# A change to a kernel

A Trainium2 kernel in raw Bass. Each change is traced through the code before it is run; then its result is given, and at the end why.

## The kernel

This version passes the check below. Parts that the changes do not touch are left out, as marked.

~~~python
import math
from contextlib import ExitStack, contextmanager
import concourse.bass as bass
from concourse import mybir
F32 = mybir.dt.float32
BF16 = mybir.dt.bfloat16
F16 = mybir.dt.float16
I32 = mybir.dt.int32
U32 = mybir.dt.uint32
ALU = mybir.AluOpType
ACT = mybir.ActivationFunctionType
AX = mybir.AxisListType
B, HH, WW, C = 8, 16, 16, 192
T = HH * WW
P = 128
NT = B * T // P
TI = T // P
NH, HD = 12, 16
CH = C // 2
# ... lines 20 to 28 left out
SR = 96
# ... lines 30 to 33 left out
def free(ap, *dims):
    return bass.AP(tensor=ap.tensor, offset=ap.offset, ap=[list(ap.ap[0])] + [list(d) for d in dims])
def rows(ap, offset, *dims):
    return bass.AP(tensor=ap.tensor, offset=offset, ap=[list(d) for d in dims])
def wait_all(eng, steady, *waits):
    values = [value if isinstance(value, int) else eng.to_reg(value) for _, value in waits]
    eng.wait_ge(waits[0][0], 1)
    eng.wait_ge(steady, 1)
    for (sem, _), value in zip(waits, values):
        eng.wait_ge(sem, value)
EARLY = 2 * FF + MF * C + C + 16
class Stage:
    def __init__(self, nc, name):
        self.nc, self.name, self.ctx, self.used = nc, name, ExitStack(), []
# ... lines 48 to 50 left out
    def __exit__(self, *e):
        left = self.ctx.__exit__(*e)
        numbers = sorted(self.used)
        first = 0
        for k in range(1, len(numbers) + 1):
            if k == len(numbers) or numbers[k] != numbers[k - 1] + 1:
                self.nc.gpsimd.sem_clear(range(numbers[first], numbers[k - 1] + 1))
                first = k
        return left
    def sb(self, name, shape, dt=F32):
        return self.ctx.enter_context(self.nc.sbuf_tensor(f"{self.name}_{name}", shape, dt))
    def ps(self, name, shape=(P, 512), dt=F32):
        return self.ctx.enter_context(self.nc.psum_tensor(f"{self.name}_{name}", list(shape), dt))
    def sem(self, name):
        sem = self.ctx.enter_context(self.nc.semaphore(f"{self.name}_{name}"))
        self.used.append(sem.num)
        return sem
    def sems(self, names):
        return [self.sem(n) for n in names.split()]
    def block(self):
        return self.ctx.enter_context(self.nc.Block())
def carve(buf, **shapes):
    tiles, at = {}, 0
# ... lines 74 to 79 left out
class Early:
    def __init__(self, st, transfers):
        self.transfers = transfers
        self.early_in, = st.sems("early_in")
# ... lines 84 to 88 left out
class LnStats:
    def __init__(self, st, G, eps):
        self.nc, self.G, self.eps = st.nc, G, eps
        self.part = st.sb("stat_part", [P, 2, TI, 6])
        self.ve = st.sb("stat_ve", [P, 2, TI])
        self.exponent = st.sb("stat_exponent", [P, TI])
        self.parts_done, self.mv_done, self.pow_done, self.kept = st.sems("stat_parts stat_mv stat_pow stat_kept")
    def init(self, pool):
        pool.sem_inc(self.kept, 2)
        self.nc.gpsimd.memset(self.exponent[:, :], -0.5).then_inc(self.pow_done, 1)
    def vector(self, nc, dve, i, u, *ready):
        for sem, value in ready:
            dve.wait_ge(sem, value)
        dve.wait_ge(self.kept, i + 1)
        for t in range(TI):
            nc.vector.bn_stats(self.part[:, u, t, :], self.G["X"][:, TI * i + t, :]).then_inc(self.parts_done, 1)
        dve.wait_ge(self.parts_done, TI * (i + 1))
        for t in range(TI):
            nc.vector.bn_aggr(self.G["MV"][:, TI * i + t, :], self.part[:, u, t, :]).then_inc(self.mv_done, 1)
    def gpsimd(self, nc, pool, i, u):
        pool.wait_ge(self.mv_done, TI * (i + 1))
# ... lines 110 to 142 stand in the diff
        self.xn = st.sb("xn", [P, 2, TI, C])
        self.both = st.sb("xT", [CH, 2, 2 * T])
        self.xT = [self.both[:, :, u * T:(u + 1) * T] for u in range(2)]
        self.psT = [st.ps(f"psT{u}") for u in range(2)]
        self.normed, self.turned, self.xT_done, self.xT_free = st.sems("xn_done xn_turned xT_done xT_free")
    def vector(self, nc, dve, i, u):
        dve.wait_ge(self.turned, i + 1)
        for t in range(TI):
            k = TI * i + t
            nc.vector.tensor_scalar(self.xn[:, u, t, :], self.G["X"][:, bass.ds(k, 1), :].rearrange("p a c -> p (a c)"),
                                    self.G["MEAN"][:, bass.ds(k, 1)], self.G["RSTD"][:, bass.ds(k, 1)],
                                    ALU.subtract, ALU.mult).then_inc(self.normed, 1)
# ... lines 155 to 157 left out
        ps = self.psT[u][0:CH, :].rearrange("p (k n) -> p k n", k=2)
# ... lines 159 to 165 left out
        ps = self.psT[u][0:CH, :].rearrange("p (k n) -> p k n", k=2)
# ... lines 167 to 177 left out
def images(eng):
    with eng.Fori(0, B // 2) as pair:
        yield pair * 2
# ... lines 181 to 190 left out
class Pieces:
    def __init__(self, st, G, name, prt, dims, n=2, dmas=1, rests=()):
        self.G, self.n, self.unit = G, n, 16 * dmas
        self.p = [st.sb(f"{name}_p{u}", [prt, 3, *dims], BF16) for u in range(n)]
        self.r = [*rests, *(st.sb(f"{name}_r{u}", [prt, *dims]) for u in range(len(rests), n))]
        self.p0, self.rest, self.p1, self.p2 = st.sems(f"{name}_p0 {name}_rest {name}_p1 {name}_p2")
        self.out = [st.sem(f"{name}_out{u}") for u in range(n)]
# ... lines 198 to 200 left out
    def init(self, act):
        for u in range(self.n):
            act.sem_inc(self.out[u], self.unit)
# ... lines 204 to 206 left out
    def vector(self, nc, dve, src, i, u):
        dve.wait_ge(self.p0, i + 1)
        nc.vector.tensor_tensor(self.r[u][:], src, self.p[u][:, 0], ALU.subtract).then_inc(self.rest, 1)
    def second(self, nc, act, i, u):
        act.wait_ge(self.rest, i + 1)
        nc.scalar.activation(self.p[u][:, 1], self.r[u][:], ACT.Copy).then_inc(self.p1, 1)
    def gpsimd(self, nc, pool, i, u):
        pool.wait_ge(self.p1, i + 1)
        nc.gpsimd.tensor_tensor(self.p[u][:, 2], self.r[u][:], self.p[u][:, 1], ALU.subtract).then_inc(self.p2, 1)
# ... lines 216 to 227 left out
    return bass.AP(tensor=base.tensor, offset=base.offset, ap=[list(d) for d in dims])
# ... lines 229 to 244 left out
        stats = LnStats(st, G, 1e-6)
# ... lines 246 to 250 left out
        psV = [st.ps(f"psV{u}") for u in range(2)]
        loaded = [st.sem(f"loaded{i}") for i in range(B)]
        ident_in, w_in, b_in, vb_in, tables_in, taps_in, band_out, first_in, kb_in, kb_out = st.sems("ident_in w_in b_in vb_in tables_in taps_in band_out first_in kb_in kb_out")
        rev_mm, rev_done, q_mm, q_free, k_mm, k_free, v_mm, v_free, e_free = st.sems("rev_mm rev_done q_mm q_free k_mm k_free v_mm v_free e_free")
        kb_step, kf_free, v_init, rbd_done, ones_done, pads_done = st.sems("kb_step kf_free v_init rbd_done ones_done pads_done")
        ps = [psE, nm.psT[0], nm.psT[1], psQ, psK]
        full, emptied = [st.sem(f"full{c}") for c in range(5)], [st.sem(f"emptied{c}") for c in range(5)]
# ... lines 258 to 402 left out
            act.sem_inc(G["steady"], 1)
# ... lines 404 to 453 left out
            def norm(i):
                dve.wait_ge(stats.kept, i + 3)
                nm.vector(nc, dve, i, i % 2)
# ... lines 457 to 517 left out
        NP, NK = B // 2, B // 2 * HG
        W2 = 2 * T
# ... lines 520 to 528 left out
        sums = [st.sb(f"sums{k}", [P, W2]) for k in range(2)]
        inv = [st.sb(f"inv{k}", [P, 4, GQ]) for k in range(2)]
# ... lines 531 to 533 left out
        V = G["VA"]
        stats = LnStats(st, G, stats_eps)
        psS, psST, psO = [st.ps(f"psS{b}") for b in range(2)], [st.ps(f"psST{b}") for b in range(2)], [st.ps(f"psO{b}") for b in range(2)]
        psA, psB = st.ps("psA"), st.ps("psB")
# ... lines 538 to 743 left out
            def residual(p, a):
                ps = (psA, psB)[a]
                dve.wait_ge(y_full, 2 * p + a + 1)
                X = G["X"][:, TI * (2 * p + a):TI * (2 * p + a + 1), :]
                nc.vector.tensor_tensor(X, ps[:, 0:TI * C].rearrange("p (t c) -> p t c", t=TI), X, ALU.add).then_inc(x_added, 1)
# ... lines 749 to 770 left out
        NP, NK = B // 2, B // 2 * HG
        W2 = 2 * T
        ring, lead, J = 4, 6, 3
        first = G["first"]
# ... lines 775 to 782 left out
        sums = [st.sb(f"sums{k}", [P, W2]) for k in range(2)]
        inv = [st.sb(f"inv{k}", [P, 4, GQ]) for k in range(2)]
# ... lines 785 to 788 left out
        stats = LnStats(st, G, stats_eps)
        psS, psST, psO = [st.ps(f"psS{b}") for b in range(2)], [st.ps(f"psST{b}") for b in range(2)], [st.ps(f"psO{b}") for b in range(2)]
        psA, psB = st.ps("psA"), st.ps("psB")
# ... lines 792 to 794 left out
        o_turned, ot_done, y_full, x_added, w_in, ident_done, ones_done = st.sems("o_turned ot_done y_full x_added w_in ident_done ones_done")
        rest_in, zeroed, x_biased = st.sems("rest_in zeroed x_biased")
# ... lines 797 to 853 left out
                        nc.gpsimd.tensor_tensor(G["X"][:, :, :], G["X"][:, :, :], free(G["pb"][:, 0:1], [0, NT], [1, C]), ALU.add).then_inc(x_biased, 1)
# ... lines 855 to 1057 left out
            def residual(p, a):
                if p == 0 and a == 0:
                    dve.wait_ge(x_biased, 1)
                ps = (psA, psB)[a]
                dve.wait_ge(y_full, 2 * p + a + 1)
                X = G["X"][:, TI * (2 * p + a):TI * (2 * p + a + 1), :]
                nc.vector.tensor_tensor(X, ps[:, 0:TI * C].rearrange("p (t c) -> p t c", t=TI), X, ALU.add).then_inc(x_added, 1)
# ... lines 1065 to 1081 left out
def l0_mlp(nc, G, w):
    with Stage(nc, "l0m") as st:
        NP, W2 = B // 2, 2 * T
        wn, bn, W1, b1, Wd, b2 = (G["mlp"][n] for n in ("wn", "bn", "W1", "b1", "W2", "b2"))
# ... lines 1086 to 1090 left out
        psY = [st.ps(f"psY{k}") for k in range(2)]
        normed, turned, xT_done, h_mm, h_done, y_full, x_added, x_biased = st.sems("normed turned xT_done h_mm h_done y_full x_added x_biased")
        xw_out, permuted, x_in = st.sems("xw_out permuted x_in")
# ... lines 1094 to 1115 left out
        def _(pe):
            def norm(p):
# ... lines 1118 to 1124 left out
            def first(p):
# ... lines 1126 to 1135 left out
            def second(p):
# ... lines 1137 to 1151 left out
        def _(act):
            def norm(p):
                if p >= 2:
                    act.wait_ge(h_mm, MF * (p - 1))
                for k in range(2):
                    act.wait_ge(turned, 2 * p + k + 1)
                    nc.scalar.activation(xT[p % 2][:, k, :], psT[k][:, :], ACT.Identity, bias=bn[:, k:k + 1], scale=wn[:, k:k + 1]).then_inc(xT_done, 1)
            def hidden(p):
                if p >= 2:
                    act.wait_ge(y_full, 2 * (p - 1))
                for m in range(MF):
                    act.wait_ge(h_mm, MF * p + m // 2 * 2 + 2)
                    nc.scalar.activation(hT[p % 2][:, m, :], psH[(MF * p + m) % 4][:, :], ACT.Gelu, bias=b1[:, m:m + 1]).then_inc(h_done, 1)
# ... lines 1165 to 1170 left out
        def _(dve):
            def norm(p):
                if p >= 2:
                    dve.wait_ge(turned, 2 * (p - 1))
                for t in range(4):
                    k = 4 * p + t
                    for dst, src in ((slice(0, C), slice(0, C)), (slice(C, 2 * P), slice(P, C))):
                        nc.vector.tensor_scalar(xn[p % 2][:, t, dst], G["X"][:, k, src], G["MEAN"][:, k:k + 1], G["RSTD"][:, k:k + 1],
                                                ALU.subtract, ALU.mult).then_inc(normed, 1)
            norm(0)
            for p in range(NP):
                if p + 1 < NP:
                    norm(p + 1)
                for a in range(2):
                    dve.wait_ge(y_full, 2 * p + a + 1)
                    if a == 0:
                        dve.wait_ge(x_biased, p + 1)
                    X = G["X"][:, 4 * p + 2 * a:4 * p + 2 * (a + 1), :]
                    nc.vector.tensor_tensor(X, psY[a][:, 0:TI * C].rearrange("p (t c) -> p t c", t=TI), X, ALU.add).then_inc(x_added, 1)
# ... lines 1190 to 1235 stand in the diff
                sp.dma_start(rows(G["xr"], (n0 + r0 * WW + c0) * C, [T * C, 2], [WW * C, h], [1, wd * C]),
                             rows(G["xw"], (n0 + n) * C, [apart(n) * C, 2], [wd * C, h], [1, wd * C])).then_inc(permuted, 16)
            sp.wait_ge(permuted, 16 * len(WINDOWS))
            sp.dma_start(X, rows(G["xr"], n0 * C, [C, P], [P * C, 2 * TI], [1, C])).then_inc(x_in, 16)
            early.start(sp)
            early.finish(sp)
        @block.gpsimd
# ... lines 1243 to 1392 stand in the diff
def landmark_tiles(G, buf, w, consts):
    t = G["marks"] = carve(buf, W=(CH, 2, 3 * C), Wo=(CH, 2, C), bones=(CH, CH), vb=(P, C), bo=(P, C), qkb=(CH, 4), hm=(CH, HB),
                           RW=(CH, 2, E), ones=(P, P), desc=(P, E), tiles_at=(P, SLOT_TILES), before=(P, E, E), steps=(P, NT))
    return [(t["W"], w["Wqkv"].rearrange("(k p) n -> p k n", p=CH)), (t["qkb"], rows(w["bqkv"], 0, [1, CH], [CH, 4])),
            (t["vb"], rows(w["bqkv"], 2 * C, [0, P], [1, C])), (t["hm"], consts["headmask"]), (t["bones"], consts["blockones"]),
            (t["Wo"], w["Wo"].rearrange("(k p) n -> p k n", p=CH)), (t["bo"], rows(w["bo"], 0, [0, P], [1, C]))]
def l2_features(nc, G, w, consts, transfers):
    with Stage(nc, "l2p") as st:
# ... lines 1401 to 1403 left out
        two = lambda name, shape: [st.sb(f"{name}{u}", shape) for u in range(2)]
        xn, xT = two("xn", [P, TI, C]), two("xT", [CH, 2, T])
        QT, KT, VZ = two("QT", [CH, 2, T]), two("KT", [CH, 2, T]), two("VZ", [P, TI, NH, 2 * HD])
        sums, kl = two("sums", [CH, 2, 2, LM]), two("kl", [CH, 2, LM])
# ... lines 1408 to 1411 left out
        psQ, psK, psV, ps1, ps3, psC = (st.ps(n) for n in ("psQ", "psK", "psV", "ps1", "ps3", "psC"))
        normed, turned, xT_done, cleared, tp_in = st.sems("normed turned xT_done cleared tp_in")
        q_mm, q_done, k_mm, k_done, v_mm, v_done, sum_done, lm_done = st.sems("q_mm q_done k_mm k_done v_mm v_done sum_done lm_done")
        l1_mm, m1_done, z1_done, e1_done, d1_done, r1_done, p1_done = st.sems("l1_mm m1_done z1_done e1_done d1_done r1_done p1_done")
# ... lines 1416 to 1422 left out
        both = lambda ap: ap.rearrange("p (a n) -> p a n", a=2)
# ... lines 1424 to 1583 left out
            def norm(i):
                u = i % 2
                if i >= 2:
                    dve.wait_ge(turned, i - 1)
                for t in range(TI):
                    k = TI * i + t
                    nc.vector.tensor_scalar(xn[u][:, t, :], G["X"][:, k, :], G["MEAN"][:, k:k + 1], G["RSTD"][:, k:k + 1], ALU.subtract, ALU.mult).then_inc(normed, 1)
# ... lines 1591 to 1657 left out
        mx, den, inv, K3C = st.sb("mx", [CH, NG]), st.sb("den", [CH, NG]), st.sb("inv", [CH, NG]), st.sb("K3C", [CH, NG, LM])
# ... lines 1659 to 1661 left out
        S = st.sb("S", [CH, NG, LM])
        ps = [st.ps(f"ps{b}") for b in range(8)]
        sm, exp_done, col_mm, col_done, bd_done, k2t_mm, k2t_done, v0_done = st.sems("sm exp_done col_mm col_done bd_done k2t_mm k2t_done v0_done")
        a0_mm, e0_done, k3c_done, x0_done, sq_mm, u2_done, d_done, s_done, q_mm, e_done, x_done, mb_mm, mb_done = st.sems(
            "a0_mm e0_done k3c_done x0_done sq_mm u2_done d_done s_done q_mm e_done x_done mb_mm mb_done")
# ... lines 1667 to 1673 left out
        EB, X = slice(0, CH), slice(CH, WIDE)
# ... lines 1675 to 1777 left out
        stats = LnStats(st, G, 1e-5)
        psO, psY = [st.ps(f"psO{k}") for k in range(D)], [st.ps(f"psY{k}") for k in range(D)]
        o_mm, o_done, y_mm, x_biased, x_done = st.sems("o_mm o_done y_mm x_biased x_done")
        block = st.block()
        X = lambda i, n=1: G["X"][:, TI * i:TI * (i + n), :]
# ... lines 1783 to 1817 left out
            def residual(i):
                dve.wait_ge(x_biased, i // 2 + 1)
                dve.wait_ge(y_mm, i + 1)
                nc.vector.tensor_tensor(X(i), psY[i % D][:, 0:TI * C].rearrange("p (t c) -> p t c", t=TI), X(i), ALU.add).then_inc(x_done, 1)
# ... lines 1822 to 1833 left out
    t, consts = G["marks"], G["consts"]
    out = [(t["RW"][:, k, :], rows(w_router, k * CH, [1, CH], [C, E]) if transposed else w_router[k * CH:(k + 1) * CH, :]) for k in range(2)]
    if constants_too:
        out += [(t[name], consts[name]) for name in ("ones", "desc", "tiles_at", "before", "steps")]
# ... lines 1838 to 1843 left out
        XN = st.sb("XN", [P, NT, C])
        xT = [st.sb(f"xT{u}", [CH, 2, T]) for u in range(2)]
        RW, ones, desc, tiles_at, before, steps_of = (G["marks"][n] for n in ("RW", "ones", "desc", "tiles_at", "before", "steps"))
        tri, onesb, earlier, count, token = (G[n] for n in ("tri", "onesb", "earlier", "count", "token"))
        grid = lambda name, dt=F32: st.sb(name, [P, NT, E], dt)
        Pb, Z, W, EQ, RK = grid("Pb"), grid("Z"), grid("W"), grid("EQ"), grid("RK")
# ... lines 1850 to 1855 left out
        S, SI, LO, HI = (st.sb(n, [P, top, NT], dt) for n, dt in (("S", F32), ("SI", I32), ("LO", I32), ("HI", I32)))
# ... lines 1857 to 1863 left out
        normed, turned, xT_done, l_mm, kept = st.sems("normed turned xT_done l_mm kept")
        exp_done, probs, imp_mm, tot_mm, tot_done, pre_mm, hot_done, low_done, tab_mm, chain, slots_done, gate_mm, gate_done = st.sems(
            "exp_done probs imp_mm tot_mm tot_done pre_mm hot_done low_done tab_mm chain slots_done gate_mm gate_done")
# ... lines 1867 to 1933 left out
                nc.vector.tensor_scalar(XN[:, k, :], G["X"][:, k, :], G["MEAN"][:, k:k + 1], G["RSTD"][:, k:k + 1], ALU.subtract, ALU.mult).then_inc(normed, 1)
# ... lines 1935 to 2033 left out
    def __init__(self, nc, G, w1t, w2t):
        self.nc, self.G, self.w1t, self.w2t = nc, G, w1t, w2t
    def __call__(self, st):
        self.w_in, = st.sems("w_in")
# ... lines 2038 to 2059 left out
        X = [st.sb(f"X{r}", [P, 2, C]) for r in range(RING)]
# ... lines 2061 to 2065 left out
        psX, psY = st.ps("psX"), st.ps("psY")
        psH = [[st.ps(f"psH{b}{t}") for t in range(2)] for b in range(2)]
        psT = [st.ps(f"psT{t}") for t in range(2)]
        x_in = [st.sem(f"x_in{r}") for r in range(RING)]
        y_out = rows_out
        xt_mm, xt_done, w_done, h_mm, h_done, ht_mm, ht_done, y_mm, y_done, y_free = st.sems("xt_mm xt_done w_done h_mm h_done ht_mm ht_done y_mm y_done y_free")
# ... lines 2072 to 2192 left out
        self.G, self.w1, self.w2, self.out = G, w1, w2, out
# ... lines 2194 to 2375 left out
def combined_inputs(nc, G, eps, rows_out):
    with Stage(nc, "l3p") as st:
# ... lines 2378 to 2453 left out
        def _(dve):
# ... lines 2455 to 2464 left out
            def norm(i):
                dve.wait_ge(stats.kept, i + 3)
                nm.vector(nc, dve, i, i % 2)
# ... lines 2468 to 2483 left out
def constants():
# ... lines 2485 to 2511 left out
        for k, e in enumerate(ext):
            rowsq[2 * (e[2] - 1) + u, W0 + u * EXT + k] = 1
    head = np.zeros((CH, HB), np.float32)
# ... lines 2515 to 2529 stand in the diff
            "steps": np.tile(f32(np.arange(NT) * P), (P, 1)), "before": np.tile(f32(np.tril(np.ones((E, E)), -1) * P), (P, 1, 1)),
            "tiles_at": np.tile(f32(np.arange(SLOT_TILES) * P), (P, 1)), "count": np.tile(np.arange(P, dtype=np.int32), (P, 1)),
            "token": np.concatenate([np.arange(NT)[None, :] * P + np.arange(P)[:, None] + n for n in (-B * T, 1)], 1).astype(np.float16), "blockones": head @ head.T,
            "koh": np.concatenate([one, one, one, win]).astype(bf), "winrows": rowsq.astype(bf)}
def window_order(x):
    import numpy as np
    images_ = x.reshape(B, T, C)
    order = [np.concatenate([(np.arange(r0, r0 + h)[:, None] * WW + np.arange(c0, c0 + wd)).ravel() for r0, c0, h, wd, _ in windows])
             for windows in (WINDOWS, WINDOWS[1:] + WINDOWS[:1])]
    return np.concatenate([images_[i][order[i % 2]] for i in range(B)])
class Network:
    def __init__(self, nc, w, consts, ctx):
        self.nc, self.w, self.consts, self.ctx = nc, w, consts, ctx
        self.G = {"consts": consts, "steady": ctx.enter_context(nc.semaphore("steady"))}
# ... lines 2544 to 2549 left out
    def sb(self, ctx, **shapes):
        for name, shape in shapes.items():
            self.G[name] = ctx.enter_context(self.nc.sbuf_tensor(name, list(shape), F32))
# ... lines 2553 to 2555 left out
    def part(self, name):
        return {k[len(name):]: v for k, v in self.w.items() if k.startswith(name)}
    def window_attention(self):
        nc, G, w = self.nc, self.G, self.part("L0_conv_")
        with ExitStack() as ctx:
            self.sb(ctx, QF=(CH, 2, B * T), VA=(WQ, 2 * B, NH, 32), VE=(2 * EXT, B // 2, NH, 32), VP=(2 * EXT, NH, 32), vb=(P, C), pb=(P, C), RT=(CH, 2, 2 * WS - 1), hm=(CH, HB))
            self.dram(BF16, kbd=(3, C), rd=(3 * REL * NH, B * T))
            G["first"] = {name: ctx.enter_context(nc.sbuf_tensor(f"first_{name}", list(shape), BF16)) for name, shape in
# ... lines 2564 to 2639 left out
~~~

## The check

Each version is built for the chip and then run in the instruction-level simulator with its race detector on. The run must end, and the outputs must be finite and agree with the reference within bounds. A version can fail by a data race, a semaphore race, a deadlock, NaN or inf, wrong values, a read of memory that it has not written, or a refusal by the build. The simulator fills memory that was never written with NaN and refuses most reads of bytes that still belong to an earlier tile. The race detector takes semaphore waits and drains, with what follows from them, as order. Queue order serves between TensorE's matmuls and transposes, except in the row-tile case below; on another engine it does not order a compute instruction's write after an earlier compute instruction's read, whatever the distance. It also counts as data races, when nothing orders them, two engines on one PSUM bank and 32-partition quadrant, reads included; two matmuls from different row tiles of one tiling mode into one bank and quadrant; and two Pool instructions in which different Q7 cores both read or both write the same 16 partitions, the cores being counted from each operand's start partition. A wait on an engine's compute instruction covers its earlier compute instructions. Most reads of SBUF or PSUM bytes last written under another tensor's name are refused, padding included.

## Change 1, to the kernel above

~~~diff
--- before.py
+++ after.py
@@ -110,33 +110,6 @@
         nc.gpsimd.tensor_scalar(self.ve[:, u, :], self.G["MV"][:, TI * i:TI * (i + 1), 1], self.eps, None, ALU.add).then_inc(self.pow_done, 1)
         pool.wait_ge(self.pow_done, i + 2)
         nc.gpsimd.tensor_tensor(self.G["RSTD"][:, TI * i:TI * (i + 1)], self.ve[:, u, :], self.exponent[:, :], ALU.pow).then_inc(self.kept, 1)
-class LoopStats:
-    def __init__(self, st, G, eps):
-        self.nc, self.G, self.eps = st.nc, G, eps
-        self.part = st.sb("stat_part", [P, 2, TI, 6])
-        self.mv = st.sb("stat_mv", [P, 2, TI, 2])
-        self.ve = st.sb("stat_ve", [P, 2, TI])
-        self.rstd = st.sb("stat_rstd", [P, 2, TI])
-        self.exponent = st.sb("stat_exponent", [P, TI])
-        self.parts_done, self.mv_done, self.pow_done, self.kept = st.sems("stat_parts stat_mv stat_pow stat_kept")
-    def init(self, pool):
-        pool.sem_inc(self.kept, 2)
-        self.nc.gpsimd.memset(self.exponent[:, :], -0.5).then_inc(self.pow_done, 1)
-    def vector(self, nc, dve, i, u, *ready):
-        wait_all(dve, self.G["steady"], *ready, (self.kept, i + 1))
-        for t in range(TI):
-            nc.vector.bn_stats(self.part[:, u, t, :], self.G["X"][:, bass.ds(TI * i + t, 1), :].rearrange("p a c -> p (a c)")).then_inc(self.parts_done, 1)
-        wait_all(dve, self.G["steady"], (self.parts_done, TI * (i + 1)))
-        for t in range(TI):
-            nc.vector.bn_aggr(self.mv[:, u, t, :], self.part[:, u, t, :]).then_inc(self.mv_done, 1)
-    def gpsimd(self, nc, pool, i, u):
-        wait_all(pool, self.G["steady"], (self.mv_done, TI * (i + 1)))
-        nc.gpsimd.tensor_scalar(self.ve[:, u, :], self.mv[:, u, :, 1], self.eps, None, ALU.add).then_inc(self.pow_done, 1)
-        pool.wait_ge(self.pow_done, 2 * i + 2)
-        nc.gpsimd.tensor_tensor(self.rstd[:, u, :], self.ve[:, u, :], self.exponent[:, :], ALU.pow).then_inc(self.pow_done, 1)
-        wait_all(pool, self.G["steady"], (self.pow_done, 2 * i + 3))
-        nc.gpsimd.tensor_copy(self.G["MV"][:, bass.ds(TI * i, TI), 0], self.mv[:, u, :, 0])
-        nc.gpsimd.tensor_copy(self.G["RSTD"][:, bass.ds(TI * i, TI)], self.rstd[:, u, :]).then_inc(self.kept, 1)
 class Normed:
     def __init__(self, st, G, weights=None):
         self.st, self.G, self.weights = st, G, weights
@@ -1190,46 +1163,52 @@
 NB, BS, LAMBDA = 8, 24, 0.01
 WF = WW // 2 + 1
 NF = HH * WF
-F1 = NF - SR
+F2 = NF - P
 GROUPS, GC = 32, C // 32
 def afno_tiles(G, buf, w, consts):
-    t = G["afno"] = carve(buf, ones=(P, P), DF=(P, TI, 2 * NF), IV=(SR, 2, 2, T), b2=(SR, 2, 2, CH), b1=(CH, 2, 2))
-    return [(t["ones"], consts["gnones"]), (t["DF"], consts["dft"]), (t["IV"], consts["idft"]),
-            *((t["b1"][:, part, :], rows(w["b1"], part * C, [1, CH], [CH, 2])) for part in range(2)),
-            *((t["b2"][:, part, :, :], rows(w["b2"], part * CH, [0, SR], [C, 2], [1, CH])) for part in range(2))]
+    t = G["afno"] = carve(buf, ones=(P, P), DF=(P, 2, TI, 2 * NF), IV=(P, 2, T), IVB=(4 * F2, 2, T))
+    return [(t["ones"], consts["gnones"]), (t["DF"], consts["dft"]), (t["IV"], consts["idft"]), (t["IVB"], consts["idftb"])]
 def l1_afno(nc, G, w, consts, transfers):
     with Stage(nc, "l1") as st:
-        ones, DF, IV, b1, b2 = (G["afno"][n] for n in ("ones", "DF", "IV", "b1", "b2"))
-        W1 = st.sb("W1", [CH, 2, 2, CH])
-        W2 = st.sb("W2", [CH, 2, 3, CH])
-        w2n = st.sb("w2n", [CH, 2, CH])
+        NP, R = B // 2, CH + 1
+        ones, DF, IV, IVB = (G["afno"][n] for n in ("ones", "DF", "IV", "IVB"))
+        W1 = st.sb("W1", [R, 2, 3, CH])
+        W2 = st.sb("W2", [R, 2, 3, CH])
+        lam = st.sb("lam", [CH, 1])
         two = lambda name, shape: [st.sb(f"{name}{u}", shape) for u in range(2)]
-        mean, var, std, rstd = two("mean", [P, GROUPS]), two("var", [P, GROUPS]), two("std", [P, GROUPS]), two("rstd", [P, GROUPS])
+        sums, squares = st.sb("sums", [P, 2, GROUPS]), st.sb("squares", [P, 2, GROUPS])
+        var, std, rstd = (st.sb(n, [P, 2, GROUPS]) for n in ("var", "std", "rstd"))
         XC, SQ, XN, XS = two("XC", [P, TI, C]), two("SQ", [P, TI, C]), two("XN", [P, TI, C]), two("XS", [P, TI, C])
-        FX, Z1, C1 = two("FX", [CH, 2, 3 * NF]), two("Z1", [CH, 2, 2 * NF]), two("C1", [CH, 2, 2 * NF])
-        Z2, C2 = two("Z2", [SR, 2, 2, 2, CH]), two("C2", [SR, 2, 2, 2, CH])
-        stats = LoopStats(st, G, 1e-5)
-        psA = [st.ps(f"psA{u}") for u in range(2)]
+        FX, C1 = st.sb("FX", [R, 2, 2, 2 * NF]), st.sb("C1", [R, 2, 2, 2 * NF])
+        UP, DN = two("UP", [CH, 2, 2 * NF]), two("DN", [CH, 2, 2 * NF])
+        LOW, C2 = two("LOW", [P, 2, 2, CH]), two("C2", [P, 2, 2, CH])
+        LOWB, C2B = st.sb("LOWB", [4 * F2, C]), st.sb("C2B", [4 * F2, C])
+        stats = LnStats(st, G, 1e-5)
         psB = [[st.ps(f"psB{u}{a}") for a in range(2)] for u in range(2)]
-        w_in, zeroed, mean_mm, mean_done, xc_done, sq_done, var_mm, var_done, eps_done, std_done, rstd_done, xn_done, xs_done = st.sems(
-            "w_in zeroed mean_mm mean_done xc_done sq_done var_mm var_done eps_done std_done rstd_done xn_done xs_done")
-        f_mm, f_done, z1_mm, z1_done, c1_done, o1_done, z2_mm, z2_done, c2_done, o2_done, y_mm, x_done = st.sems(
-            "f_mm f_done z1_mm z1_done c1_done o1_done z2_mm z2_done c2_done o2_done y_mm x_done")
+        psY = [st.ps(f"psY{u}") for u in range(2)]
+        psM, psV = st.ps("psM"), st.ps("psV")
+        w_in, zeroed, negated, sum_done, mean_mm, xc_done, sq_done, square_done, var_mm, eps_done, std_done, rstd_done, xn_done, xs_done = st.sems(
+            "w_in zeroed negated sum_done mean_mm xc_done sq_done square_done var_mm eps_done std_done rstd_done xn_done xs_done")
+        f_mm, f_done, z1_mm, r_done, c1_done, z2_mm, zb_mm, low_done, c2_done, lowb_done, cb_done, y_mm, x_done = st.sems(
+            "f_mm f_done z1_mm r_done c1_done z2_mm zb_mm low_done c2_done lowb_done cb_done y_mm x_done")
         early = Early(st, transfers)
         xw_out, permuted, x_in = st.sems("xw_out permuted x_in")
         block = st.block()
-        N_IN = 16 * 2 * NB
+        N_IN = 16 * (2 * NB + 4)
+        Z = 6
         @block.sync
         def _(sp):
             X, n0 = G["X"][:, NT - 2 * TI:, :], (B - 2) * T
-            sp.sem_inc(x_in, 16 * (B // 2 - 1))
-            sp.wait_ge(zeroed, 2)
+            sp.wait_ge(zeroed, Z)
             for n in range(NB):
                 a, k = n // 4, n % 4
                 r = slice(k * BS, (k + 1) * BS)
                 of_block = lambda ap: rows(ap, n * BS * BS, [BS, BS], [NB * BS * BS, 2], [1, BS])
-                sp.dma_start(W1[r, :, a, r], of_block(w["w1"])).then_inc(w_in, 16)
+                sp.dma_start(W1[r, a, 1:3, r], of_block(w["w1"])).then_inc(w_in, 16)
                 sp.dma_start(W2[r, a, 1:3, r], of_block(w["w2"])).then_inc(w_in, 16)
+            for a in range(2):
+                sp.dma_start(W1[CH:R, a, 1:3, :], rows(w["b1"], a * CH, [C, 1], [C, 2], [1, CH])).then_inc(w_in, 16)
+                sp.dma_start(W2[CH:R, a, 1:3, :], rows(w["b2"], a * CH, [C, 1], [C, 2], [1, CH])).then_inc(w_in, 16)
             sp.dma_start(rows(G["xw"], n0 * C, [C, P], [P * C, 2 * TI], [1, C]), X).then_inc(xw_out, 16)
             sp.wait_ge(xw_out, 16)
             for r0, c0, h, wd, n in WINDOWS:
@@ -1243,150 +1222,250 @@
         def _(pool):
             nc.gpsimd.memset(W1[:], 0.0).then_inc(zeroed, 1)
             nc.gpsimd.memset(W2[:], 0.0).then_inc(zeroed, 1)
+            nc.gpsimd.memset(lam[:, :], -LAMBDA).then_inc(negated, 1)
             stats.init(pool)
             pool.wait_ge(w_in, N_IN)
-            nc.gpsimd.tensor_scalar(W2[:, :, 0, :], W2[:, :, 2, :], -1.0, None, ALU.mult).then_inc(zeroed, 1)
-            with images(pool) as pair:
-                for u in range(2):
-                    i = pair + u
-                    pool.wait_ge(xn_done, i + 1)
-                    pool.wait_ge(x_done, i + 1)
-                    nc.gpsimd.tensor_tensor(XS[u][:], G["X"][:, bass.ds(TI * i, TI), :], XN[u][:], ALU.add).then_inc(xs_done, 1)
-                for u in range(2):
-                    stats.gpsimd(nc, pool, pair + u, u)
+            pool.wait_ge(zeroed, Z)
+            nc.gpsimd.tensor_scalar(W1[:, :, 0, :], W1[:, :, 2, :], -1.0, None, ALU.mult).then_inc(negated, 1)
+            nc.gpsimd.tensor_scalar(W2[:, :, 0, :], W2[:, :, 2, :], -1.0, None, ALU.mult).then_inc(negated, 1)
+            def with_norm(i):
+                pool.wait_ge(xn_done, i + 1)
+                if i >= 2:
+                    pool.wait_ge(x_done, i - 1)
+                nc.gpsimd.tensor_tensor(XS[i % 2][:], G["X"][:, TI * i:TI * (i + 1), :], XN[i % 2][:], ALU.add).then_inc(xs_done, 1)
+            for p in range(NP):
+                if p:
+                    stats.gpsimd(nc, pool, 2 * p - 2, 0)
+                with_norm(2 * p)
+                if p:
+                    stats.gpsimd(nc, pool, 2 * p - 1, 1)
+                with_norm(2 * p + 1)
+            for u in range(2):
+                stats.gpsimd(nc, pool, B - 2 + u, u)
         @block.tensor
         def _(pe):
-            pe.sem_inc(x_done, 2)
-            pe.sem_inc(y_mm, 2)
-            with images(pe) as pair:
-                pe.wait_ge(x_in, 8 * pair + 16)
-                for u in range(2):
-                    i = pair + u
-                    pe.wait_ge(x_done, i + 1)
+            def mean(p):
+                pe.wait_ge(sum_done, 2 * p + 2)
+                if p:
+                    pe.wait_ge(xc_done, 2 * p)
+                nc.tensor.matmul(psM[:, 0:2 * GROUPS], ones[:, :], sums[:, :, :].rearrange("p u g -> p (u g)"), start=True, stop=True).then_inc(mean_mm, 1)
+            def variance(p):
+                pe.wait_ge(square_done, 2 * p + 2)
+                if p:
+                    pe.wait_ge(eps_done, p)
+                nc.tensor.matmul(psV[:, 0:2 * GROUPS], ones[:, :], squares[:, :, :].rearrange("p u g -> p (u g)"), start=True, stop=True).then_inc(var_mm, 1)
+            def forward(i):
+                u = i % 2
+                pe.wait_ge(xn_done, i + 1)
+                if i >= 2:
+                    pe.wait_ge(c2_done, i - 1)
+                    pe.wait_ge(cb_done, i // 2)
+                for a in range(2):
                     for t in range(TI):
-                        mm = nc.tensor.matmul(psA[u][:, 0:C], ones[:, :], G["X"][:, bass.ds(TI * i + t, 1), :].rearrange("p a c -> p (a c)"), start=(t == 0), stop=(t == 1))
-                    mm.then_inc(mean_mm, 1)
-                for u in range(2):
-                    i = pair + u
-                    pe.wait_ge(sq_done, i + 1)
-                    for t in range(TI):
-                        mm = nc.tensor.matmul(psA[u][:, 0:C], ones[:, :], SQ[u][:, t, :], start=(t == 0), stop=(t == 1))
-                    mm.then_inc(var_mm, 1)
-                for u in range(2):
-                    i = pair + u
-                    pe.wait_ge(xn_done, i + 1)
+                        mm = nc.tensor.matmul(psB[u][a][0:CH, 0:2 * NF], XN[u][:, t, a * CH:(a + 1) * CH], DF[:, u, t, :], start=(t == 0), stop=(t == 1))
+                    mm.then_inc(f_mm, 1)
+            def first(i):
+                u = i % 2
+                if i == 0:
+                    pe.wait_ge(negated, 3)
+                for a in range(2):
+                    pe.wait_ge(f_done, 2 * i + a + 1)
+                    ps = psB[u][a]
+                    re, im = FX[:, u, a, 0:NF], FX[:, u, a, NF:]
+                    nc.tensor.matmul(ps[0:CH, 0:NF], W1[:, a, 1, :], re, start=True, stop=False)
+                    nc.tensor.matmul(ps[0:CH, 0:NF], W1[:, a, 0, :], im, start=False, stop=True)
+                    nc.tensor.matmul(ps[0:CH, NF:2 * NF], W1[:, a, 1, :], im, start=True, stop=False)
+                    nc.tensor.matmul(ps[0:CH, NF:2 * NF], W1[:, a, 2, :], re, start=False, stop=True).then_inc(z1_mm, 1)
+            def second(i):
+                u = i % 2
+                f0 = u * (NF + F2)
+                for a in range(2):
+                    pe.wait_ge(c1_done, 2 * i + a + 1)
+                    o = psB[u][0][:, 2 * a * CH:2 * (a + 1) * CH]
+                    nc.tensor.matmul(o, C1[:, a, 0, f0:f0 + P], W2[:, a, 1:3, :].rearrange("p k c -> p (k c)"), start=True, stop=False)
+                    mm = nc.tensor.matmul(o, C1[:, a, 1, f0:f0 + P], W2[:, a, 0:2, :].rearrange("p k c -> p (k c)"), start=False, stop=True)
+                mm.then_inc(z2_mm, 1)
+            def second_rest(p):
+                for part in range(2):
                     for a in range(2):
-                        for t in range(TI):
-                            mm = nc.tensor.matmul(psB[u][a][0:CH, 0:2 * NF], XN[u][:, t, a * CH:(a + 1) * CH], DF[:, t, :], start=(t == 0), stop=(t == 1))
-                    mm.then_inc(f_mm, 1)
-                for u in range(2):
-                    i = pair + u
-                    pe.wait_ge(f_done, i + 1)
-                    pe.wait_ge(zeroed, 3)
-                    for a in range(2):
-                        nc.tensor.matmul(psB[u][a][0:CH, 0:2 * NF], W1[:, 0, a, :], FX[u][:, a, NF:3 * NF], start=True, stop=False)
-                        mm = nc.tensor.matmul(psB[u][a][0:CH, 0:2 * NF], W1[:, 1, a, :], FX[u][:, a, 0:2 * NF], start=False, stop=True)
-                    mm.then_inc(z1_mm, 1)
-                for u in range(2):
-                    i = pair + u
-                    pe.wait_ge(o1_done, i + 1)
-                    for f in range(2):
-                        f0 = f * F1
-                        for a in range(2):
-                            o = psB[u][f][0:SR, 2 * a * CH:2 * (a + 1) * CH]
-                            nc.tensor.matmul(o, C1[u][:, a, f0:f0 + SR], W2[:, a, 1:3, :].rearrange("p k c -> p (k c)"), start=True, stop=False)
-                            mm = nc.tensor.matmul(o, C1[u][:, a, NF + f0:NF + f0 + SR], W2[:, a, 0:2, :].rearrange("p k c -> p (k c)"), start=False, stop=True)
-                    mm.then_inc(z2_mm, 1)
-                for u in range(2):
-                    i = pair + u
-                    pe.wait_ge(o2_done, i + 1)
-                    for t in range(TI):
-                        for f in range(2):
-                            for part in range(2):
-                                mm = nc.tensor.matmul(psA[u][:, t * C:(t + 1) * C], IV[:, f, part, t * P:(t + 1) * P], C2[u][:, f, :, part, :],
-                                                      start=(f == 0 and part == 0), stop=(f == 1 and part == 1))
-                    mm.then_inc(y_mm, 1)
+                        o = psB[0][1][2 * F2 * part:2 * F2 * (part + 1), a * CH:(a + 1) * CH]
+                        nc.tensor.matmul(o, C1[:, a, 0, P:P + 2 * F2], W2[:, a, 1 + part, :], start=True, stop=False)
+                        mm = nc.tensor.matmul(o, C1[:, a, 1, P:P + 2 * F2], W2[:, a, part, :], start=False, stop=True)
+                mm.then_inc(zb_mm, 1)
+            def backward(i):
+                u = i % 2
+                pe.wait_ge(c2_done, i + 1)
+                if i >= 2:
+                    pe.wait_ge(x_done, i - 1)
+                for t in range(TI):
+                    for part in range(2):
+                        nc.tensor.matmul(psY[u][:, t * C:(t + 1) * C], IV[:, part, t * P:(t + 1) * P], C2[u][:, :, part, :], start=(part == 0), stop=False)
+                    if t == 0:
+                        pe.wait_ge(cb_done, i // 2 + 1)
+                    mm = nc.tensor.matmul(psY[u][:, t * C:(t + 1) * C], IVB[:, u, t * P:(t + 1) * P], C2B[:, :], start=False, stop=True)
+                mm.then_inc(y_mm, 1)
+            mean(0)
+            variance(0)
+            for p in range(NP):
+                forward(2 * p)
+                forward(2 * p + 1)
+                if p + 1 < NP:
+                    mean(p + 1)
+                first(2 * p)
+                first(2 * p + 1)
+                if p + 1 < NP:
+                    variance(p + 1)
+                second(2 * p)
+                second(2 * p + 1)
+                second_rest(p)
+                backward(2 * p)
+                backward(2 * p + 1)
         @block.scalar
         def _(act):
-            with images(act) as pair:
-                for u in range(2):
-                    i = pair + u
-                    act.wait_ge(xc_done, i + 1)
-                    nc.scalar.activation(SQ[u][:], XC[u][:], ACT.Square).then_inc(sq_done, 1)
-                for u in range(2):
-                    i = pair + u
-                    act.wait_ge(eps_done, i + 1)
-                    nc.scalar.activation(std[u][:, :], var[u][:, :], ACT.Sqrt).then_inc(std_done, 1)
-                for u in range(2):
-                    i = pair + u
-                    act.wait_ge(f_mm, i + 1)
-                    for a in range(2):
-                        nc.scalar.activation(FX[u][:, a, NF:3 * NF], psB[u][a][0:CH, 0:2 * NF], ACT.Copy)
-                        ev = nc.scalar.activation(FX[u][:, a, 0:NF], psB[u][a][0:CH, NF:2 * NF], ACT.Copy, scale=-1.0)
-                    ev.then_inc(f_done, 1)
-                for u in range(2):
-                    i = pair + u
-                    act.wait_ge(z1_mm, i + 1)
-                    for a in range(2):
-                        for part in range(2):
-                            ev = nc.scalar.activation(Z1[u][:, a, part * NF:(part + 1) * NF], psB[u][a][0:CH, part * NF:(part + 1) * NF], ACT.Identity, bias=b1[:, part, a:a + 1])
-                    ev.then_inc(z1_done, 1)
+            def square(i):
+                act.wait_ge(xc_done, i + 1)
+                if i >= 2:
+                    act.wait_ge(square_done, i - 1)
+                nc.scalar.activation(SQ[i % 2][:], XC[i % 2][:], ACT.Square).then_inc(sq_done, 1)
+            def root(p):
+                act.wait_ge(eps_done, p + 1)
+                nc.scalar.activation(std[:], var[:], ACT.Sqrt).then_inc(std_done, 1)
+            def spectrum(i):
+                u = i % 2
+                for a in range(2):
+                    act.wait_ge(f_mm, 2 * i + a + 1)
+                    if i >= 2:
+                        act.wait_ge(z1_mm, 2 * i + a - 3)
+                    nc.scalar.activation(FX[0:CH, u, a, :], psB[u][a][0:CH, 0:2 * NF], ACT.Copy).then_inc(f_done, 1)
+            def shrunk(i, a):
+                u = i % 2
+                act.wait_ge(z1_mm, 2 * i + a + 1)
+                if i >= 2:
+                    act.wait_ge(c1_done, 2 * i + a - 3)
+                nc.scalar.activation(UP[u][:, a, :], psB[u][a][0:CH, 0:2 * NF], ACT.Relu, bias=lam[:, 0:1], scale=1.0)
+                nc.scalar.activation(DN[u][:, a, :], psB[u][a][0:CH, 0:2 * NF], ACT.Relu, bias=lam[:, 0:1], scale=-1.0).then_inc(r_done, 1)
+            act.wait_ge(negated, 1)
+            act.wait_ge(zeroed, Z)
+            square(0)
+            square(1)
+            root(0)
+            for p in range(NP):
+                spectrum(2 * p)
+                spectrum(2 * p + 1)
+                if p + 1 < NP:
+                    square(2 * p + 2)
+                    square(2 * p + 3)
+                shrunk(2 * p, 0)
+                shrunk(2 * p, 1)
+                shrunk(2 * p + 1, 0)
+                shrunk(2 * p + 1, 1)
+                if p + 1 < NP:
+                    root(p + 1)
         @block.vector
         def _(dve):
-            per_group = lambda ap: ap.rearrange("p (g c) -> p g c", g=GROUPS)
-            with images(dve) as pair:
+            V = nc.vector
+            by_group = lambda ap: free(ap, [GC, GROUPS], [C, TI], [1, GC])
+            spread = lambda ap: free(ap, [0, TI], [1, GROUPS], [0, GC])
+            in_groups = lambda ap: ap.rearrange("p t (g c) -> p t g c", g=GROUPS)
+            by_part = lambda ap: ap.rearrange("p (k n) -> p k n", k=2)
+            X = lambda i: G["X"][:, TI * i:TI * (i + 1), :]
+            def total(p):
+                if p == NP - 1:
+                    dve.wait_ge(x_in, 16)
+                if p:
+                    dve.wait_ge(mean_mm, p)
                 for u in range(2):
-                    i = pair + u
-                    dve.wait_ge(mean_mm, i + 1)
-                    nc.vector.tensor_reduce(mean[u][:, :], per_group(psA[u][:, 0:C]), AX.X, ALU.add).then_inc(mean_done, 1)
-                    dve.wait_ge(mean_done, i + 1)
-                    for t in range(TI):
-                        ins = nc.vector.tensor_tensor(per_group(XC[u][:, t, :]), per_group(G["X"][:, bass.ds(TI * i + t, 1), :].rearrange("p a c -> p (a c)")),
-                                                      free(mean[u][:, 0:1], [1, GROUPS], [0, GC]), ALU.subtract)
-                    ins.then_inc(xc_done, 1)
+                    V.tensor_reduce(sums[:, u, :], by_group(G["X"][:, TI * (2 * p + u), 0:1]), AX.XY, ALU.add).then_inc(sum_done, 1)
+            def centre(p):
+                dve.wait_ge(mean_mm, p + 1)
                 for u in range(2):
-                    i = pair + u
-                    dve.wait_ge(var_mm, i + 1)
-                    nc.vector.tensor_reduce(var[u][:, :], per_group(psA[u][:, 0:C]), AX.X, ALU.add).then_inc(var_done, 1)
-                    dve.wait_ge(var_done, i + 1)
-                    nc.vector.tensor_scalar(var[u][:, :], var[u][:, :], 1e-5, None, ALU.add).then_inc(eps_done, 1)
+                    V.tensor_tensor(in_groups(XC[u][:]), in_groups(X(2 * p + u)), spread(psM[:, u * GROUPS:u * GROUPS + 1]), ALU.subtract).then_inc(xc_done, 1)
+            def square_total(p):
+                if p:
+                    dve.wait_ge(var_mm, p)
                 for u in range(2):
-                    i = pair + u
-                    dve.wait_ge(std_done, i + 1)
-                    nc.vector.reciprocal(rstd[u][:, :], std[u][:, :]).then_inc(rstd_done, 1)
-                    dve.wait_ge(rstd_done, 4 * i + 1)
-                    nc.vector.tensor_tensor(std[u][:, :], rstd[u][:, :], rstd[u][:, :], ALU.mult).then_inc(rstd_done, 1)
-                    dve.wait_ge(rstd_done, 4 * i + 2)
-                    nc.vector.scalar_tensor_tensor(std[u][:, :], std[u][:, :], -0.5, var[u][:, :], ALU.mult, ALU.mult).then_inc(rstd_done, 1)
-                    dve.wait_ge(rstd_done, 4 * i + 3)
-                    nc.vector.scalar_tensor_tensor(rstd[u][:, :], std[u][:, :], 1.5, rstd[u][:, :], ALU.add, ALU.mult).then_inc(rstd_done, 1)
-                    dve.wait_ge(rstd_done, 4 * i + 4)
-                    for t in range(TI):
-                        ins = nc.vector.tensor_tensor(per_group(XN[u][:, t, :]), per_group(XC[u][:, t, :]), free(rstd[u][:, 0:1], [1, GROUPS], [0, GC]), ALU.mult)
-                    ins.then_inc(xn_done, 1)
+                    dve.wait_ge(sq_done, 2 * p + u + 1)
+                    V.tensor_reduce(squares[:, u, :], by_group(SQ[u][:, 0, 0:1]), AX.XY, ALU.add).then_inc(square_done, 1)
+            def with_eps(p):
+                dve.wait_ge(var_mm, p + 1)
+                V.tensor_scalar(var[:], psV[:, 0:2 * GROUPS].rearrange("p (u g) -> p u g", u=2), 1e-5, None, ALU.add).then_inc(eps_done, 1)
+            def scale(p):
+                dve.wait_ge(std_done, p + 1)
+                V.reciprocal(rstd[:], std[:]).then_inc(rstd_done, 1)
+                dve.wait_ge(rstd_done, 4 * p + 1)
+                V.tensor_tensor(std[:], rstd[:], rstd[:], ALU.mult).then_inc(rstd_done, 1)
+                dve.wait_ge(rstd_done, 4 * p + 2)
+                V.scalar_tensor_tensor(std[:], std[:], -0.5, var[:], ALU.mult, ALU.mult).then_inc(rstd_done, 1)
+                dve.wait_ge(rstd_done, 4 * p + 3)
+                V.scalar_tensor_tensor(rstd[:], std[:], 1.5, rstd[:], ALU.add, ALU.mult).then_inc(rstd_done, 1)
+                dve.wait_ge(rstd_done, 4 * p + 4)
+            def norm(p):
                 for u in range(2):
-                    i = pair + u
-                    dve.wait_ge(z1_done, i + 1)
-                    nc.vector.tensor_scalar(C1[u][:], Z1[u][:], -LAMBDA, LAMBDA, ALU.max, ALU.min).then_inc(c1_done, 1)
-                    dve.wait_ge(c1_done, i + 1)
-                    nc.vector.tensor_tensor(C1[u][:], Z1[u][:], C1[u][:], ALU.subtract).then_inc(o1_done, 1)
-                for u in range(2):
-                    i = pair + u
-                    dve.wait_ge(z2_mm, i + 1)
-                    dve.wait_ge(w_in, N_IN)
-                    for f in range(2):
-                        ins = nc.vector.tensor_tensor(Z2[u][:, f], psB[u][f][0:SR, 0:4 * CH].rearrange("p (a k c) -> p a k c", a=2, k=2), b2[:], ALU.add)
-                    ins.then_inc(z2_done, 1)
-                    dve.wait_ge(z2_done, i + 1)
-                    nc.vector.tensor_scalar(C2[u][:], Z2[u][:], -LAMBDA, LAMBDA, ALU.max, ALU.min).then_inc(c2_done, 1)
-                    dve.wait_ge(c2_done, i + 1)
-                    nc.vector.tensor_tensor(C2[u][:], Z2[u][:], C2[u][:], ALU.subtract).then_inc(o2_done, 1)
-                for u in range(2):
-                    i = pair + u
-                    dve.wait_ge(y_mm, i + 3)
-                    dve.wait_ge(xs_done, i + 1)
-                    nc.vector.tensor_tensor(G["X"][:, bass.ds(TI * i, TI), :], psA[u][:, 0:TI * C].rearrange("p (t c) -> p t c", t=TI), XS[u][:], ALU.add).then_inc(x_done, 1)
-                    stats.vector(nc, dve, i, u, (x_done, i + 3))
+                    i = 2 * p + u
+                    if p:
+                        dve.wait_ge(f_mm, 2 * i - 2)
+                        dve.wait_ge(xs_done, i - 1)
+                    V.tensor_tensor(in_groups(XN[u][:]), in_groups(XC[u][:]), spread(rstd[:, u, 0:1]), ALU.mult).then_inc(xn_done, 1)
+            def hidden(i, a):
+                u = i % 2
+                dve.wait_ge(r_done, 2 * i + a + 1)
+                if i >= 2:
+                    dve.wait_ge(z2_mm, i - 1)
+                    dve.wait_ge(zb_mm, i // 2)
+                V.tensor_tensor(C1[0:CH, a, :, u * NF:(u + 1) * NF], by_part(UP[u][:, a, :]), by_part(DN[u][:, a, :]), ALU.subtract).then_inc(c1_done, 1)
+            def result(i):
+                u = i % 2
+                ps = psB[u][0][:, 0:4 * CH].rearrange("p (a k c) -> p a k c", a=2, k=2)
+                dve.wait_ge(z2_mm, i + 1)
+                if i >= 2:
+                    dve.wait_ge(y_mm, i - 1)
+                V.tensor_scalar(LOW[u][:], ps, -LAMBDA, None, ALU.min).then_inc(low_done, 1)
+                dve.wait_ge(low_done, i + 1)
+                V.scalar_tensor_tensor(C2[u][:], ps, LAMBDA, LOW[u][:], ALU.max, ALU.add).then_inc(c2_done, 1)
+            def result_rest(p):
+                ps = psB[0][1][0:4 * F2, 0:C]
+                dve.wait_ge(zb_mm, p + 1)
+                if p:
+                    dve.wait_ge(y_mm, 2 * p)
+                V.tensor_scalar(LOWB[:, :], ps, -LAMBDA, None, ALU.min).then_inc(lowb_done, 1)
+                dve.wait_ge(lowb_done, p + 1)
+                V.scalar_tensor_tensor(C2B[:, :], ps, LAMBDA, LOWB[:, :], ALU.max, ALU.add).then_inc(cb_done, 1)
+            def residual(i):
+                dve.wait_ge(y_mm, i + 1)
+                dve.wait_ge(xs_done, i + 1)
+                V.tensor_tensor(X(i), psY[i % 2][:, 0:TI * C].rearrange("p (t c) -> p t c", t=TI), XS[i % 2][:], ALU.add).then_inc(x_done, 1)
+                stats.vector(nc, dve, i, i % 2, (x_done, i + 1))
+            V.memset(FX[CH:R, :, :, 0:NF], 1.0).then_inc(zeroed, 1)
+            V.memset(FX[CH:R, :, :, NF:], 0.0).then_inc(zeroed, 1)
+            V.memset(C1[CH:R, :, 0, :], 1.0).then_inc(zeroed, 1)
+            V.memset(C1[CH:R, :, 1, :], 0.0).then_inc(zeroed, 1)
+            total(0)
+            centre(0)
+            square_total(0)
+            with_eps(0)
+            scale(0)
+            norm(0)
+            for p in range(NP):
+                if p:
+                    residual(2 * p - 1)
+                if p + 1 < NP:
+                    total(p + 1)
+                    centre(p + 1)
+                    square_total(p + 1)
+                hidden(2 * p, 0)
+                hidden(2 * p, 1)
+                if p + 1 < NP:
+                    with_eps(p + 1)
+                hidden(2 * p + 1, 0)
+                hidden(2 * p + 1, 1)
+                result(2 * p)
+                result_rest(p)
+                result(2 * p + 1)
+                if p + 1 < NP:
+                    scale(p + 1)
+                    norm(p + 1)
+                residual(2 * p)
+            residual(B - 1)
 LM = 16
 SEG = T // LM
 NG = 2 * B
@@ -2515,15 +2594,16 @@
     head[np.arange(CH), np.arange(CH) // HD] = 1
     unit = np.eye(T).reshape(T, HH, WW)
     freq = np.fft.rfft2(unit, norm="ortho").reshape(T, NF)
-    dft = np.concatenate([freq.real, freq.imag], 1).reshape(TI, P, 2 * NF).transpose(1, 0, 2)
+    turned = np.roll(freq, F2, 1)
+    dft = np.stack([np.concatenate([f.real, f.imag], 1).reshape(TI, P, 2 * NF) for f in (freq, turned)]).transpose(2, 0, 1, 3)
     eye = np.eye(NF).reshape(NF, HH, WF)
     inv = np.stack([np.fft.irfft2(eye * z, s=(HH, WW), norm="ortho").reshape(NF, T) for z in (1, 1j)])
-    idft = np.zeros((SR, 2, 2, T))
-    idft[:, 0] = inv[:, :SR].transpose(1, 0, 2)
-    idft[SR - F1:, 1] = inv[:, SR:].transpose(1, 0, 2)
+    idftb = np.zeros((2, 2, F2, 2, T))
+    for u in range(2):
+        idftb[:, u, :, u] = inv[:, P:]
     bf = np.dtype("bfloat16")
     return {"ident": np.eye(P, dtype=np.float32), "reverse": f32(np.eye(KS)[::-1]), "headmask": head,
-            "gnones": np.full((P, P), 1 / (T * GC), np.float32), "dft": f32(dft), "idft": f32(idft),
+            "gnones": np.full((P, P), 1 / (T * GC), np.float32), "dft": f32(dft), "idft": f32(inv[:, :P].transpose(1, 0, 2)), "idftb": f32(idftb.reshape(4 * F2, 2, T)),
             "zeros": np.zeros((8 * C,), np.float32), "ones": np.ones((P, P), np.float32),
             "tri": np.triu(np.ones((P, P))).astype(bf), "onesb": np.ones((P, P)).astype(bf), "desc": np.tile(f32(E - np.arange(E)), (P, 1)),
             "earlier": np.concatenate([np.kron(np.triu(np.ones((NT, NT)), 1), np.eye(E)), np.tile(np.eye(E), (NT, 1))], 1).astype(bf),
~~~

### Trace

1. Hunks in order.
 - `LoopStats` removed.
 - `afno_tiles`: DF becomes (P,2,TI,288), IV (128,2,256), IVB (64,2,256); b1 and b2 go. F2 = 144-128 = 16.
 - `l1_afno` allocations: W1/W2 with 97 rows, FX/C1 shared by a pair, UP/DN, LOW/C2, LOWB/C2B, `LnStats`, psB×4, psY×2, psM, psV.
 - sync: `zeroed` 6, four bias-row DMAs, no seed on `x_in`.
 - Pool, PE, ACT and DVE: loops over `images` become Python loops over NP = 4.
 - constants: `dft` with a rolled copy, `idft`, `idftb`.

2. Removed class. Do other stages lose their statistics? Every printed constructor elsewhere is `LnStats(st, G, ...)`. The line that makes `stats` in `combined_inputs` is left out. `LnStats.vector` writes MV, and `gpsimd` writes RSTD, so both results of the old class are still made.

3. Space. The carve takes 128+1152+512+512 = 2304 floats, against 2116 before. EARLY is `2 * FF + MF * C + C + 16`; FF is left out. With MF = FF/128, FF = 512 gives 2000, too small even for the old carve. FF = 640 gives 2448 and 768 gives 2896, so the new one fits if that buffer has EARLY floats. Stage tiles shrink: Z2/C2 took 12 KiB and LOW/C2 take 6 KiB. PSUM is 4+2+1+1 = 8 banks, exactly the total.

4. Weight rows. W1 memset, W2 memset and four DVE memsets make `zeroed` 6, matching `Z = 6`. DMAs on `w_in`: 8×2 + 2×2 = 20, and `N_IN` = 16×20. Row 96 gets b1 through `rows(w["b1"], a * CH, [C, 1], [C, 2], [1, CH])`: part stride C, half stride CH, as in the old loads. Does a memset land after a DMA? sp waits for all six. Pool negates after `w_in` and `Z`; PE waits `negated` 3 before `first(0)`. ACT's `negated` 1 is the lam memset, the first of increments that all come from Pool.

5. Who writes row 96 of FX and C1? The DVE memsets do, under the same names. ACT waits `zeroed` 6 before `f_done`, which PE awaits; C1's memsets precede `c1_done` on DVE. The real half holds 1 and the imaginary half 0, so `W1[1]·re + W1[0]·im` adds b_re once, and `W1[1]·im + W1[2]·re` adds b_im once. W2 is alike. No unwritten byte enters the contraction of 97.

6. Frequency layout. `np.roll(freq, 16, 1)` puts frequencies 128..143 in columns 0..15 and 0..127 in 16..143. C1 columns for u=1 start at 144, so 144:160 hold 128..143 and 160:288 hold 0..127. `f0` is 0 or 160, and 160+128 = 288, in bounds. `second_rest` reads 128:160: image 0's last 16, then image 1's. Output rows are part*32 + u*16 + f. `idftb` (2,2,16,2,T) reshaped to 64 rows has that order, zero for the other image. The values agree.

7. Shrinkage. UP-DN = relu(z-0.01) - relu(-z-0.01). The other form, max(z,0.01)+min(z,-0.01), is z-0.01 above, 0 inside, z+0.01 below. `sums` adds t and the six channels; `gnones` = 1/(T*GC) finishes the mean. The AP `[6,32],[192,2],[1,6]` stays in one image's 384 floats.

8. psB. Could PE overwrite a bank still being read? `first` waits `f_done` 2i+a+1. `second(i)` writes psB[u][0] after `c1_done` 2i+1, after ACT's UP and DN reads. `second_rest` writes psB[0][1] after `c1_done` 4p+4. `forward(i)` for i=2 waits `c2_done` 1 and `cb_done` 1; for i=7, `c2_done` 6 and `cb_done` 3. These cover `result(i-2)` and `result_rest`. Every reader is finished first.

9. PSUM bits. The Trainium skill's PSUM page says a start clears the bits of the whole bank in the written quadrants. In `first`, `second`, `second_rest` and `backward` each group ends before the next start in that bank, and finished data stays. `backward` mixes K=128 and K=64 into psY. Are these different row tiles of one mode? Both start at row 0 and differ in size; each size has a single row tile there, so the stated conflict does not match, and queue order serves.

10. psM and psV. `mean(p)` waits `xc_done` 2p, `variance(p)` waits `eps_done` p. `sums` is rewritten after `mean_mm` p, `squares` after `var_mm` p. psY: `backward(i)` waits `x_done` i-1, the read by `residual(i-2)`.

11. Same-engine write after read on DVE. XC in `centre(1)` against `norm(0)`: `mean_mm` 2 follows `sum_done` 4, from DVE instructions after `norm(0)`. rstd in `scale(1)` against `norm(0)`: `std_done` 2 follows `eps_done` 2, issued after `norm(0)`. LOW in `result(2)`: `y_mm` 1 follows `c2_done` 1. LOWB: `y_mm` 2p follows `cb_done` p. X(i) in `residual`: `y_mm` follows `xn_done`, after `centre`. std and var have the `rstd_done` chain and `std_done`. Each closes.

12. Cross-engine reuse: FX by `z1_mm` 2i+a-3, UP/DN by `c1_done` 2i+a-3, C1 by `z2_mm` i-1 and `zb_mm` i//2, SQ by `square_done` i-1, XN by `f_mm` 2i-2 and `xs_done` i-1, XS by `x_done` i-1. At i=2, a=0: z1_mm 1, c1_done 1, z2_mm 1, zb_mm 1, f_mm 2, xs_done 1; each is exactly image 0's share.

13. Deadlock? Trip p=0: `centre(1)` needs mean(1), after forward 0,1. `square_total(1)` needs ACT squares after `spectrum(1)`; hidden(0,0) needs shrunk after those squares; variance(1) follows first(1). All are reachable. Middle p=1: `norm(2)` needs `xs_done` 4; Pool's stats(1) needs `mv_done` 4 from `residual(1)`, at the top of that trip. `residual(3)` needs `kept` 4, 2 + stats 0,1. p=2: `total(3)` waits `x_in` 16, which depends only on sp's start. Last: `residual(7)` needs `kept` 8, from stats up to 5, issued by Pool before with_norm(7). No cycle.

14. Legality. No instruction has two PSUM inputs; DVE's two SBUF inputs start at partition 0; Pool touches no PSUM; outputs start at partitions 0 or 32; tensor operands have at most three free dims.

15. Forecast: a pass. The riskiest new access is `second_rest` into psB[0][1], closed by `cb_done` before the next `forward` and by `c1_done` before the write. What remains is the left-out size of FF and the mixed K in psY.

Verdict before the run: it passes the check (chance of passing: 83 in 100).

### Result

The version passed the check. It also gave the right result on a Trainium2 chip.

## Why change 1 passed

A near version failed with a data race:

~~~text
RaceCondition: Serialization hazard (Pool instruction with Q7 core 6 writing SBUF partitions 96-111 then Pool instruction with Q7 core 0 writing SBUF partitions 96-111): the earlier instruction is Pool instruction #131 and engine Pool is only synchronized with Pool instructions through #129 when the current instruction issues; two Q7 cores both reading, or both writing, the same 16 SBUF partitions at the same time can corrupt data and hang the Pool engine (seen on trn2 hardware). Make the Pool engine wait for the earlier instruction's completion before it issues the current one.
Earlier instruction:
[cut]
~~~

From that version to this one (the hunks that bear on the fault; one other is left out):

~~~diff
--- before.py
+++ after.py
@@ -1195,5 +1195,5 @@
         xw_out, permuted, x_in = st.sems("xw_out permuted x_in")
         block = st.block()
-        N_IN = 16 * (2 * NB + 6)
+        N_IN = 16 * (2 * NB + 4)
         Z = 6
         @block.sync
@@ -1223,8 +1223,4 @@
             nc.gpsimd.memset(W1[:], 0.0).then_inc(zeroed, 1)
             nc.gpsimd.memset(W2[:], 0.0).then_inc(zeroed, 1)
-            nc.gpsimd.memset(FX[CH:R, :, :, 0:NF], 1.0).then_inc(zeroed, 1)
-            nc.gpsimd.memset(FX[CH:R, :, :, NF:], 0.0).then_inc(zeroed, 1)
-            nc.gpsimd.memset(C1[CH:R, :, 0, :], 1.0).then_inc(zeroed, 1)
-            nc.gpsimd.memset(C1[CH:R, :, 1, :], 0.0).then_inc(zeroed, 1)
             nc.gpsimd.memset(lam[:, :], -LAMBDA).then_inc(negated, 1)
             stats.init(pool)
@@ -1438,4 +1436,8 @@
                 V.tensor_tensor(X(i), psY[i % 2][:, 0:TI * C].rearrange("p (t c) -> p t c", t=TI), XS[i % 2][:], ALU.add).then_inc(x_done, 1)
                 stats.vector(nc, dve, i, i % 2, (x_done, i + 1))
+            V.memset(FX[CH:R, :, :, 0:NF], 1.0).then_inc(zeroed, 1)
+            V.memset(FX[CH:R, :, :, NF:], 0.0).then_inc(zeroed, 1)
+            V.memset(C1[CH:R, :, 0, :], 1.0).then_inc(zeroed, 1)
+            V.memset(C1[CH:R, :, 1, :], 0.0).then_inc(zeroed, 1)
             total(0)
             centre(0)
~~~

The risky place is the row of constants at partition 96 of FX and C1, next to the Pool memsets of W1 and W2. Those cover rows 0 to 96 from partition 0, so Q7 core 6 writes partitions 96-111. In the near version Pool then ran `nc.gpsimd.memset(FX[CH:R, :, :, 0:NF], 1.0)`, whose operand starts at 96, so core 0 writes the same group. No wait stood between them. The message says core 6, then core 0, on partitions 96-111, with Pool synchronized only through #129 and the earlier instruction #131. That is likely the W2 memset against the first FX memset; the buffers are not named. The rule comes from the message and the stated check.

This version issues `V.memset(FX[CH:R, :, :, 0:NF], 1.0)` and its three companions on the Vector engine, which has no Q7 cores. The Pool operands left in this stage's printed lines all start at partition 0, so each core keeps its own 16 partitions. The values still arrive in time: ACT does `act.wait_ge(zeroed, Z)` before the `f_done` that PE needs, and the C1 memsets precede `c1_done` on DVE.

The near version also had `N_IN = 16 * (2 * NB + 6)`, 352, while the 20 DMAs on `w_in` in this version give 320. Unless the hunk that is left out held two more, Pool would then have waited for ever; the shown run stopped at the race and does not test this.

The trace in hindsight. The forecast was right. Steps 4 and 5 carry part of it: the count of 20 DMAs against `N_IN`, and DVE as the writer of row 96. No step compares start partitions of neighbouring Pool instructions, the risk that the near version shows.
Step 14 is false: "outputs start at partitions 0 or 32". The four DVE memsets start at 96.
Step 12 is false: "each is exactly image 0's share". `zb_mm` 1 comes from `second_rest(0)`, which covers images 0 and 1.
Step 3 rested on the left-out FF and an assumed MF = FF/128, and step 2 met a left-out constructor; the build and run settle both for this version. The mixed K in psY (step 9) passed the checker, and the chip result was right.

To carry over. When a memset of a few high partitions is placed on Pool beside one that starts at partition 0, count the Q7 cores from each operand's start and look for a completion wait between the two. When bias loads change, recount the DMAs against the awaited total.
